# A change to a kernel

A Trainium2 kernel in Tile for eight cores. Each change is traced through the code before it is run; then its result is given, and at the end why.

## The reference

~~~python
import numpy as np
import jax
import jax.numpy as jnp
def _softmax(x, axis=-1):
    return jax.nn.softmax(x, axis=axis)
def _gelu(x):
    return jax.nn.gelu(x, approximate=True)
def _silu(x):
    return jax.nn.silu(x)
def _sigmoid(x):
    return jax.nn.sigmoid(x)
def _layernorm(x, axis=-1, eps=1e-5):
    m = jnp.mean(x, axis=axis, keepdims=True)
    v = jnp.var(x, axis=axis, keepdims=True)
    return (x - m) / jnp.sqrt(v + eps)
def _scatter_add(tgt, idx, src, axis=0):
    return tgt.at[idx].add(src)
def _segment_sum(src, seg, n):
    return jax.ops.segment_sum(src, seg, n)
kernel_name = 'mk_metaformer_d1_conv_nchw256_f18715'
def setup_float32(seed: int = 0):
    np.random.seed(seed)
    _w = jnp.asarray
    def _rec_inputs():
        import jax
        import jax.numpy as jnp
        _gk = jax.random.key(0)
        x = -0.000929 + 1 * jax.random.normal(jax.random.fold_in(_gk, 1), (1, 256, 64, 64), jnp.float32)
        return x
    x = _rec_inputs()
    def _L0_conv_setup():
        import jax, jax.numpy as jnp
        import numpy as np
        N_FEAT = 256
        NUM_HEADS = 8
        EPS = 1e-12
        def _l2norm(t):
            n = jnp.linalg.norm(t, axis=-1, keepdims=True)
            return t / jnp.maximum(n, EPS)
        key = jax.random.key(0)
        k1, k2, k3 = jax.random.split(key, 3)
        b, c, h, w = (1, N_FEAT, 64, 64)
        x = jax.random.normal(k1, (b, c, h, w), dtype=jnp.float32)
        w_qkv = jax.random.normal(k2, (3 * c, c), dtype=jnp.float32) * (1.0 / np.sqrt(c))
        w_proj = jax.random.normal(k3, (c, c), dtype=jnp.float32) * (1.0 / np.sqrt(c))
        temperature = jnp.ones((NUM_HEADS, 1, 1), dtype=jnp.float32)
        return {'x': x, 'w_qkv': w_qkv, 'w_proj': w_proj, 'temperature': temperature}
    _L0_conv_all = _L0_conv_setup()
    _L0_conv_in = {k: v for k, v in _L0_conv_all.items() if k in ('w_qkv', 'w_proj', 'temperature', )}
    del _L0_conv_all
    def _L0_ffn_setup():
        import jax, jax.numpy as jnp
        import numpy as np
        N_EXPERTS = 8
        TOP_K = 2
        key = jax.random.key(0)
        ks = jax.random.split(key, 5)
        B, T, C, E, H = (8, 2048, 256, 8, 682)
        scale = 1.0 / np.sqrt(C)
        return {'x': jax.random.normal(ks[0], (B, T, C), dtype=jnp.float32), 'router_w': jax.random.normal(ks[1], (E, C), dtype=jnp.float32) * scale, 'w1': jax.random.normal(ks[2], (E, H, C), dtype=jnp.float32) * scale, 'w2': jax.random.normal(ks[3], (E, C, H), dtype=jnp.float32) * (1.0 / np.sqrt(H)), 'w3': jax.random.normal(ks[4], (E, H, C), dtype=jnp.float32) * scale}
    _L0_ffn_all = _L0_ffn_setup()
    _L0_ffn_in = {k: v for k, v in _L0_ffn_all.items() if k in ('router_w', 'w1', 'w2', 'w3', )}
    del _L0_ffn_all
    return {
        "x": x,
        "L0_conv_w_qkv": _L0_conv_in["w_qkv"],
        "L0_conv_w_proj": _L0_conv_in["w_proj"],
        "L0_conv_temperature": _L0_conv_in["temperature"],
        "L0_ffn_router_w": _L0_ffn_in["router_w"],
        "L0_ffn_w1": _L0_ffn_in["w1"],
        "L0_ffn_w2": _L0_ffn_in["w2"],
        "L0_ffn_w3": _L0_ffn_in["w3"],
    }
def reference_float32(x, L0_conv_w_qkv, L0_conv_w_proj, L0_conv_temperature, L0_ffn_router_w, L0_ffn_w1, L0_ffn_w2, L0_ffn_w3):
    import jax
    import jax.numpy as jnp
    def _L0_conv_ref(x, w_qkv, w_proj, temperature):
        import jax, jax.numpy as jnp
        import numpy as np
        N_FEAT = 256
        NUM_HEADS = 8
        EPS = 1e-12
        def _l2norm(t):
            n = jnp.linalg.norm(t, axis=-1, keepdims=True)
            return t / jnp.maximum(n, EPS)
        b, c, h, w = x.shape
        heads = temperature.shape[0]
        d = c // heads
        hw = h * w
        xf = x.reshape(b, c, hw)
        qkv = jnp.einsum('oc,bcs->bos', w_qkv, xf)
        qkv = qkv.reshape(b, 3, heads, d, hw)
        q, k, v = (qkv[:, 0], qkv[:, 1], qkv[:, 2])
        q = jnp.swapaxes(q, -2, -1)
        k = jnp.swapaxes(k, -2, -1)
        v = jnp.swapaxes(v, -2, -1)
        q = _l2norm(q)
        k = _l2norm(k)
        attn = jnp.einsum('bhsd,bhtd->bhst', q, k) * temperature[None]
        attn = jax.nn.softmax(attn, axis=-1)
        out = jnp.einsum('bhst,bhtd->bhsd', attn, v)
        out = out.transpose(0, 2, 1, 3).reshape(b, c, h, w)
        out = jnp.einsum('oc,bchw->bohw', w_proj, out)
        return out
    def _L0_ffn_ref(x, router_w, w1, w2, w3):
        import jax, jax.numpy as jnp
        import numpy as np
        N_EXPERTS = 8
        TOP_K = 2
        B, T, C = x.shape
        flat = x.reshape(-1, C)
        logits = flat @ router_w.T
        probs = jax.nn.softmax(logits, axis=-1)
        topk_probs, topk_idx = jax.lax.top_k(probs, TOP_K)
        topk_probs = topk_probs / (jnp.sum(topk_probs, axis=-1, keepdims=True) + 1e-09)
        onehot = jax.nn.one_hot(topk_idx, N_EXPERTS, dtype=flat.dtype)
        gates = jnp.einsum('nk,nke->ne', topk_probs, onehot)
        h1 = jnp.einsum('nc,ehc->neh', flat, w1)
        h3 = jnp.einsum('nc,ehc->neh', flat, w3)
        h = jax.nn.silu(h1) * h3
        y = jnp.einsum('neh,ech->nec', h, w2)
        out = jnp.einsum('ne,nec->nc', gates, y)
        return out.reshape(B, T, C)
    def _gn(v, G=32, eps=1e-5):
        B_, C_, H_, W_ = v.shape
        g = v.reshape(B_, G, C_ // G, H_, W_)
        m = jnp.mean(g, axis=(2, 3, 4), keepdims=True)
        s = jnp.var(g, axis=(2, 3, 4), keepdims=True)
        return ((g - m) / jnp.sqrt(s + eps)).reshape(v.shape)
    def _ln_c(v, eps=1e-6):
        m = jnp.mean(v, axis=1, keepdims=True)
        s = jnp.var(v, axis=1, keepdims=True)
        return (v - m) / jnp.sqrt(s + eps)
    def _ln_t(v, eps=1e-5):
        m = jnp.mean(v, axis=-1, keepdims=True)
        s = jnp.var(v, axis=-1, keepdims=True)
        return (v - m) / jnp.sqrt(s + eps)
    def _to_tokens(v):
        B_, C_, H_, W_ = v.shape
        return v.reshape(B_, C_, H_ * W_).transpose(0, 2, 1)
    def _from_tokens(t, like):
        B_, C_, H_, W_ = like.shape
        return t.transpose(0, 2, 1).reshape(B_, C_, H_, W_)
    x = x + _L0_conv_ref(_ln_c(x), L0_conv_w_qkv, L0_conv_w_proj, L0_conv_temperature)
    t = _to_tokens(x)
    t = t + _L0_ffn_ref(_ln_t(t), L0_ffn_router_w, L0_ffn_w1, L0_ffn_w2, L0_ffn_w3)
    x = _from_tokens(t, x)
    return x
_drawn_inputs = setup_float32
def setup_float32(seed=0):
    import zlib
    import numpy as np
    out = dict(_drawn_inputs(seed))
    spreads = {'L0_conv_temperature': (1.0, 0.2)}
    factors = {}
    for name, (base, spread) in spreads.items():
        noise = np.random.default_rng([zlib.crc32(name.encode()), seed]).standard_normal(out[name].shape)
        drawn = base * np.exp(spread * noise) if base else spread * noise
        out[name] = jnp.asarray(drawn.astype(out[name].dtype))
    for name, factor in factors.items():
        out[name] = (out[name] * factor).astype(out[name].dtype)
    return out
def setup_inputs():
    return {k: jnp.asarray(v).astype(jnp.bfloat16) for k, v in setup_float32(0).items()}
def reference(**inputs):
    out = reference_float32(**{k: v.astype(jnp.float32) for k, v in inputs.items()})
    return jax.tree.map(lambda v: v.astype(jnp.bfloat16), out)
~~~

## The kernel

This version passes the check below. Lines that stand in the diff are not repeated here, as marked.

~~~python
# ... lines 1 to 3 stand in the diff
from concourse.masks import make_identity
F32 = mybir.dt.float32
BF = mybir.dt.bfloat16
# ... lines 7 to 12 stand in the diff
NT = S // P
D = 32
E = 8
H = 682
HP = 768
# ... lines 18 to 26 stand in the diff
    nc = tc.nc
    x = ins["x"]
    w_qkv = ins["L0_conv_w_qkv"]
    w_proj = ins["L0_conv_w_proj"]
    temp = ins["L0_conv_temperature"]
    router = ins["L0_ffn_router_w"]
    w1, w2, w3 = ins["L0_ffn_w1"], ins["L0_ffn_w2"], ins["L0_ffn_w3"]
    out = outs[0]
    pid = nc.partition_id()
    x2 = x.rearrange("b c h w -> (b c) (h w)")
    xv = x2.rearrange("(k p) s -> p k s", p=P)
    xo = x2.rearrange("(k p) (j r) -> p k j r", p=P, r=256)
    ov = out.rearrange("b c h w -> (b c) (h w)").rearrange("(k p) (j r) -> p k j r", p=P, r=256)
    with (
        tc.sbuf_pool(name="const", bufs=1) as const,
# ... lines 42 to 192 stand in the diff
                    tp = ps_m.tile([P, 2, P], BF, name="m")
                    for o in range(2):
                        nc.tensor.transpose(tp[:, o, :], wp_nat[:, o, k * P:(k + 1) * P], ident[:])
                    nc.vector.tensor_copy(wpT[:, k, :], tp[:].rearrange("p o c -> p (o c)"))
                rn32 = small.tile([E, C], F32, name="rn32")
                nc.vector.tensor_copy(rn32[:], r_nat[:])
                tpr = ps_m.tile([P, 2, E], F32, name="m")
                for k in range(2):
                    nc.tensor.transpose(tpr[:, k, :], rn32[:, k * P:(k + 1) * P], ident32[0:E, 0:E])
                nc.vector.tensor_copy(rT[:], tpr[:])
                for wi, wn in enumerate((w1n, w3n)):
                    for k in range(2):
                        tp = ps_m.tile([P, HP], BF, name="m")
                        for t in range(HT):
                            nc.tensor.transpose(tp[:, t * P:(t + 1) * P], wn[:, t, k * P:(k + 1) * P], ident[:])
                        o = (wi * 2 + k) * HP
                        nc.vector.tensor_copy(wmine[:, o:o + HP], tp[:])
                for t0 in range(0, HT, 3):
                    tp = ps_m.tile([P, 3, C], BF, name="m")
                    for t in range(3):
                        for k in range(2):
                            nc.tensor.transpose(tp[:, t, k * P:(k + 1) * P], w2n[:, k, (t0 + t) * P:(t0 + t + 1) * P], ident[:])
                    o = 4 * HP + t0 * C
                    nc.vector.tensor_copy(wmine[:, o:o + 3 * C], tp[:].rearrange("p t c -> p (t c)"))
                with tc.collective(replica_groups=GROUPS, shared_outs=[wex[:]], sems=1) as cc:
# ... lines 218 to 313 stand in the diff
~~~

## The check

Each version is built for the chip and then run in the instruction-level simulator with its race detector on. The run must end, and the outputs must be finite and agree with the reference within bounds. A version can fail by a data race, a semaphore race, a deadlock, NaN or inf, wrong values, a read of memory that it has not written, or a refusal by the build. The simulator fills memory that was never written with NaN and refuses most reads of bytes that still belong to an earlier tile. Tile gives a tile its slot at its first write; tiles of one tag take their slots in the order in which the code first writes them, while other ready work may be reordered; a deadlock over slots is found when the kernel is built. The race detector takes semaphore waits and drains, with what follows from them, as order. Queue order serves between TensorE's matmuls and transposes, except in the row-tile case below; on another engine it does not order a compute instruction's write after an earlier compute instruction's read, whatever the distance. It also counts as data races, when nothing orders them, two engines on one PSUM bank and 32-partition quadrant, reads included; two matmuls from different row tiles of one tiling mode into one bank and quadrant; and two Pool instructions in which different Q7 cores both read or both write the same 16 partitions, the cores being counted from each operand's start partition. A wait on an engine's compute instruction covers its earlier compute instructions. Most reads of SBUF or PSUM bytes last written under another tensor's name are refused, padding included.

## Change 1, to the kernel above

~~~diff
--- before.py
+++ after.py
@@ -1,3 +1,4 @@
+import numpy as np
 import concourse.bass as bass
 import concourse.tile as tile
 from concourse import mybir
@@ -7,6 +8,7 @@
 ALU = mybir.AluOpType
 ACT = mybir.ActivationFunctionType
 AX = mybir.AxisListType
+ONE2 = float(np.frombuffer(np.uint32(0x3F803F80).tobytes(), np.float32)[0])
 P = 128
 C = 256
 S = 4096
@@ -18,9 +20,8 @@
 HT = HP // P
 WF = 4 * HP + HT * C
 GROUPS = [list(range(8))]
-NCH = 4
-JJ = 16 // NCH
-SC = JJ * 256
+CHUNKS = (4, 4, 4, 3, 1)
+GT = 8
 def input_shard_spec():
     return {}
 def kernel(tc, ins, outs):
@@ -42,151 +43,180 @@
         tc.sbuf_pool(name="big", bufs=1) as big,
         tc.sbuf_pool(name="work", bufs=2) as work,
         tc.sbuf_pool(name="small", bufs=2) as small,
+        tc.sbuf_pool(name="pt", bufs=4) as ptp,
+        tc.psum_pool(name="ps_s", bufs=2) as ps_s,
+        tc.psum_pool(name="ps_av", bufs=1) as ps_av,
+        tc.psum_pool(name="ps_h", bufs=2) as ps_h,
+        tc.psum_pool(name="ps_m", bufs=1) as ps_m,
     ):
-        x_sb = big.tile([P, 2, S], BF, name="x_sb")
-        wq_nat = const.tile([96, C], BF, name="wq_nat")
-        for i in range(3):
-            nc.scalar.dma_start(out=wq_nat[i * 32:(i + 1) * 32, :], in_=w_qkv[bass.ds(pid * 32 + i * 256, 32), :])
-        for g in range(4):
-            nc.sync.dma_start(out=x_sb[:, :, g * 1024:(g + 1) * 1024], in_=xv[:, :, g * 1024:(g + 1) * 1024])
-        t_sb = const.tile([P, 1], BF, name="t_sb")
-        nc.gpsimd.dma_start(out=t_sb[:], in_=temp.rearrange("h a b -> h (a b)")[bass.ds(pid, 1), :].broadcast_to([P, 1]))
-        wp_nat = const.tile([P, 2, C], BF, name="wp_nat")
-        nc.scalar.dma_start(out=wp_nat[:], in_=w_proj.rearrange("(k p) c -> p k c", p=P))
-        r_nat = const.tile([E, C], BF, name="r_nat")
-        nc.scalar.dma_start(out=r_nat[:], in_=router[:, :])
+        qx = big.tile([P, S], BF, name="qx")
+        kx = big.tile([P, S], BF, name="kx")
+        vx = big.tile([P, NT, 33], BF, name="vx")
+        wmine = big.tile([P, WF], BF, name="wmine")
         w1n = big.tile([P, HT, C], BF, name="w1n")
         w3n = big.tile([P, HT, C], BF, name="w3n")
         w2n = big.tile([P, 2, HP], BF, name="w2n")
-        HM = 5 * P
-        for wn, w in ((w1n, w1), (w3n, w3)):
-            nc.gpsimd.memset(wn[:, 5, :], 0.0)
-            wsel = w[bass.ds(pid, 1), :, :]
-            nc.sync.dma_start(out=wn[:, 0:5, :], in_=wsel[:, 0:HM, :].rearrange("e (t p) c -> p (e t) c", p=P))
-            nc.sync.dma_start(out=wn[0:H - HM, 5, :], in_=wsel[:, HM:H, :].rearrange("e h c -> (e h) c"))
-        nc.gpsimd.memset(w2n[:, :, H:HP], 0.0)
-        nc.sync.dma_start(out=w2n[:, :, 0:H], in_=w2[bass.ds(pid, 1), :, :].rearrange("e (k p) h -> p (e k) h", p=P))
         xown = big.tile([P, 2, 16, D], BF, name="xown")
-        for k in range(2):
-            nc.scalar.dma_start(out=xown[:, k, :, :], in_=xo[:, k, :, bass.ds(pid * D, D)])
+        ht = big.tile([P, 2, HP], BF, name="ht")
+        wq_nat = const.tile([96, C], BF, name="wq_nat")
+        t_sb = const.tile([P, 1], BF, name="t_sb")
+        tf = const.tile([P, 1], F32, name="tf")
+        wp_nat = const.tile([P, 2, C], BF, name="wp_nat")
+        r_nat = const.tile([E, C], BF, name="r_nat")
         ident = const.tile([P, P], BF, name="ident")
-        make_identity(nc, ident[:])
         ident32 = const.tile([P, P], F32, name="ident32")
-        make_identity(nc, ident32[:])
-        mhalf = const.tile([P, 1], F32, name="mhalf")
-        nc.gpsimd.memset(mhalf[:], -0.5)
-        wall = big.tile([P, 2, 97], BF, name="wall")
+        mhalf = const.tile([P, 3 * GT], F32, name="mhalf")
+        wall = const.tile([P, 2, 97], BF, name="wall")
         onesc = const.tile([P, 1], BF, name="onesc")
-        nc.vector.memset(onesc[:], 1.0)
-        nc.vector.memset(wall[:, :, 96:97], 1.0)
-        qx = big.tile([P, S], BF, name="qx")
-        kx = big.tile([P, S], BF, name="kx")
-        vx = big.tile([P, NT, 33], BF, name="vx")
-        nc.gpsimd.memset(qx[32:64, :], 0.0)
-        nc.gpsimd.memset(qx[64:128, :], 0.0)
-        nc.gpsimd.memset(kx[32:64, :], 0.0)
-        nc.gpsimd.memset(kx[64:128, :], 0.0)
-        nc.gpsimd.memset(kx[32:33, :], 1.0)
-        nc.gpsimd.memset(vx[:, :, 32:33], 1.0)
-        xsq = big.tile([P, 2, S], BF, name="xsq")
+        warm = const.tile([P, 512], BF, name="warm")
+        dum = const.tile([P, 1], F32, name="dum")
         wpT = const.tile([P, 2, C], BF, name="wpT")
         rT = const.tile([P, 2, E], F32, name="rT")
-        wmine = big.tile([P, WF], BF, name="wmine")
-        wex = big.tile([P, E, WF], BF, name="wex")
-        recv = big.tile([P, NCH, E, 2 * JJ * D], BF, name="recv")
-        tf = const.tile([P, 1], F32, name="tf")
-        nc.vector.tensor_copy(tf[:], t_sb[:])
-        with tc.psum_pool(name="pp", bufs=2) as pp:
+        sel4 = const.tile([P, 2, E], F32, name="sel4")
+        fold = const.tile([P, D], F32, name="fold")
+        with tc.sbuf_pool(name="xp", bufs=1) as xp:
+            x_sb = xp.tile([P, 2, S], BF, name="x_sb")
+            xsq = xp.tile([P, 2, S], BF, name="xsq")
+            for i in range(3):
+                nc.scalar.dma_start(out=wq_nat[i * 32:(i + 1) * 32, :], in_=w_qkv[bass.ds(pid * 32 + i * 256, 32), :])
+            cuts = (0, 1024, 2048, 3072, 3584, 4096)
+            for lo, hi in zip(cuts[:-1], cuts[1:]):
+                nc.sync.dma_start(out=x_sb[:, :, lo:hi], in_=xv[:, :, lo:hi])
+            make_identity(nc, ident[:])
+            nc.gpsimd.dma_start(out=t_sb[:], in_=temp.rearrange("h a b -> h (a b)")[bass.ds(pid, 1), :].broadcast_to([P, 1]))
+            nc.sync.dma_start(out=wp_nat[:], in_=w_proj.rearrange("(k p) c -> p k c", p=P))
+            nc.sync.dma_start(out=r_nat[:], in_=router[:, :])
+            HM = 5 * P
+            for wn, w in ((w1n, w1), (w3n, w3)):
+                wsel = w[bass.ds(pid, 1), :, :]
+                nc.sync.dma_start(out=wn[:, 0:5, :], in_=wsel[:, 0:HM, :].rearrange("e (t p) c -> p (e t) c", p=P))
+                nc.sync.dma_start(out=wn[0:H - HM, 5, :], in_=wsel[:, HM:H, :].rearrange("e h c -> (e h) c"))
+            nc.sync.dma_start(out=w2n[:, :, 0:H], in_=w2[bass.ds(pid, 1), :, :].rearrange("e (k p) h -> p (e k) h", p=P))
+            for k in range(2):
+                nc.sync.dma_start(out=xown[:, k, :, :], in_=xo[:, k, :, bass.ds(pid * D, D)])
+            nc.vector.memset(warm[:], 0.0)
+            nc.vector.memset(dum[:], 1.0)
+            nc.vector.memset(onesc[:], 1.0)
+            nc.vector.memset(wall[:, :, 96:97], 1.0)
+            nc.vector.memset(vx[:, :, 32:33], 1.0)
+            nc.scalar.activation(dum[:], dum[:], ACT.Sqrt)
+            nc.gpsimd.memset(mhalf[:], -0.5)
+            for r in (slice(32, 64), slice(64, 128)):
+                nc.gpsimd.memset(qx[r, :].bitcast(F32), 0.0)
+                nc.vector.memset(kx[r, :].bitcast(F32), 0.0)
+            nc.gpsimd.memset(kx[32:33, :].bitcast(F32), ONE2)
+            wps = ps_m.tile([P, 512], F32, name="m")
+            for i in range(16):
+                nc.tensor.matmul(wps[:], lhsT=warm[:, 0:P], rhs=warm[:], start=True, stop=True)
             wsum = small.tile([96, 1], F32, name="wsum")
             nc.vector.reduce_sum(wsum[:], wq_nat[:], axis=AX.X)
             wmean = small.tile([96, 1], F32, name="wmean")
             nc.vector.tensor_scalar(out=wmean[:], in0=wsum[:], scalar1=1.0 / C, scalar2=None, op0=ALU.mult)
             wcen = small.tile([96, C], BF, name="wcen")
             nc.vector.tensor_scalar(out=wcen[:], in0=wq_nat[:], scalar1=wmean[:], scalar2=None, op0=ALU.subtract)
+            wtp = ps_av.tile([P, 2, 96], BF, name="wtp", tag="av")
             for k in range(2):
-                tp = pp.tile([P, 512], BF, name="tp", tag="tq")
-                nc.tensor.transpose(tp[:, 0:96], wcen[:, k * P:(k + 1) * P], ident[0:96, 0:96])
-                nc.vector.tensor_copy(wall[:, k, 0:96], tp[:, 0:96])
-            NG = 4
-            TG = NT // NG
-            for g in range(NG):
-                sl = slice(g * 1024, (g + 1) * 1024)
-                nc.vector.tensor_tensor(out=xsq[:, 0, sl], in0=x_sb[:, 0, sl], in1=x_sb[:, 0, sl], op=ALU.mult)
-                nc.scalar.activation(xsq[:, 1, sl], x_sb[:, 1, sl], ACT.Square)
-                ps = pp.tile([P, 2, 4, 128], F32, name="qkv")
-                for i in range(TG):
-                    t = g * TG + i
-                    o = ps[:, i // 4, i % 4, :]
-                    ts = slice(t * P, (t + 1) * P)
-                    for k in range(2):
-                        nc.tensor.matmul(o[:, 0:97], lhsT=x_sb[:, k, ts], rhs=wall[:, k, :], start=(k == 0 and i % 4 == 0), stop=(k == 1), skip_group_check=True)
-                    for k in range(2):
-                        nc.tensor.matmul(o[:, 97:98], lhsT=xsq[:, k, ts], rhs=onesc[:], start=False, stop=(k == 1), skip_group_check=True)
-                pv = ps.rearrange("p a b f -> p (a b) f")
-                st = small.tile([P, 3, TG], F32, name="st")
-                sqt = work.tile([P, TG, 64], F32, name="sqt")
-                nc.scalar.activation(sqt[:], pv[:, :, 0:64], ACT.Square)
-                nc.vector.reduce_sum(st[:, 1:3, :].rearrange("p a t -> p t a"), sqt[:].rearrange("p t (a d) -> p t a d", a=2), axis=AX.X)
-                sm = small.tile([P, TG, 2], F32, name="sm")
-                nc.vector.tensor_scalar(out=sm[:], in0=pv[:, :, 96:98], scalar1=1.0 / C, scalar2=None, op0=ALU.mult)
-                m2 = small.tile([P, TG], F32, name="m2")
+                nc.tensor.transpose(wtp[:, k, :], wcen[:, k * P:(k + 1) * P], ident[0:96, 0:96])
+            nc.vector.tensor_copy(wall[:, :, 0:96], wtp[:])
+            nc.vector.tensor_copy(tf[:], t_sb[:])
+            for lo, hi in zip(cuts[:-1], cuts[1:]):
+                nc.vector.tensor_tensor(out=xsq[:, 0, lo:hi], in0=x_sb[:, 0, lo:hi], in1=x_sb[:, 0, lo:hi], op=ALU.mult)
+                nc.scalar.activation(xsq[:, 1, lo:hi], x_sb[:, 1, lo:hi], ACT.Square)
+            xr = x_sb[:].rearrange("p k (h c j) -> p k j h c", j=16, h=2)
+            xqr = xsq[:].rearrange("p k (h c j) -> p k j h c", j=16, h=2)
+            def qkv_group(g):
+                tl = slice(g * GT, (g + 1) * GT)
+                gp = [ps_h.tile([P, 4, P], F32, name="h") for _ in range(2)]
+                sqt = work.tile([P, GT, 2, 32], F32, name="sqt")
+                n2 = small.tile([P, GT, 2], F32, name="n2")
+                sm = small.tile([P, GT, 2], F32, name="sm")
+                for b in range(2):
+                    bl = slice(b * 4, b * 4 + 4)
+                    for i in range(4):
+                        t = g * GT + b * 4 + i
+                        for k in range(2):
+                            nc.tensor.matmul(gp[b][:, i, 0:97], lhsT=xr[:, k, t // 2, t % 2, :], rhs=wall[:, k, :], start=(k == 0 and i == 0), stop=(k == 1), skip_group_check=True)
+                        for k in range(2):
+                            nc.tensor.matmul(gp[b][:, i, 97:98], lhsT=xqr[:, k, t // 2, t % 2, :], rhs=onesc[:], start=False, stop=(k == 1), skip_group_check=True)
+                    nc.scalar.activation(sqt[:, bl, :, :], gp[b][:, :, 0:64].rearrange("p i (a d) -> p i a d", a=2), ACT.Square)
+                    nc.vector.tensor_scalar(out=sm[:, bl, :], in0=gp[b][:, :, 96:98], scalar1=1.0 / C, scalar2=None, op0=ALU.mult)
+                    nc.vector.reduce_sum(n2[:, bl, :], sqt[:, bl, :, :], axis=AX.X)
+                m2 = small.tile([P, GT], F32, name="m2")
                 nc.vector.tensor_tensor(out=m2[:], in0=sm[:, :, 0], in1=sm[:, :, 0], op=ALU.mult)
-                var = small.tile([P, TG], F32, name="var")
+                var = small.tile([P, GT], F32, name="var")
                 nc.vector.tensor_tensor(out=var[:], in0=sm[:, :, 1], in1=m2[:], op=ALU.subtract)
-                nc.vector.tensor_scalar(out=var[:], in0=var[:], scalar1=0.0, scalar2=1e-6, op0=ALU.max, op1=ALU.add)
-                nc.vector.reciprocal(st[:, 0, :], var[:])
-                sr = small.tile([P, 3, TG], F32, name="sr")
-                nc.scalar.activation(sr[:], st[:], ACT.Sqrt)
-                nf = small.tile([P, 2, TG], F32, name="nf")
+                nf = small.tile([P, GT, 3], F32, name="nf")
+                nc.vector.tensor_scalar(out=nf[:, :, 2], in0=var[:], scalar1=0.0, scalar2=1e-6, op0=ALU.max, op1=ALU.add)
+                nc.vector.scalar_tensor_tensor(out=nf[:, :, 0:2], in0=nf[:, :, 2:3].broadcast_to([P, GT, 2]), scalar=1e-24, in1=n2[:], op0=ALU.mult, op1=ALU.max)
+                f = small.tile([P, GT, 3], F32, name="f")
+                if g == 0:
+                    rf = small.tile([P, GT, 3], F32, name="rf")
+                    nc.vector.reciprocal(rf[:], nf[:])
+                    nc.scalar.activation(f[:], rf[:], ACT.Sqrt)
+                    nc.scalar.activation(dum[:], f[:, 0, 0:1], ACT.Exp, scale=0.0)
+                else:
+                    nc.gpsimd.tensor_tensor(out=f[:].rearrange("p i a -> p (i a)"), in0=nf[:].rearrange("p i a -> p (i a)"), in1=mhalf[:], op=ALU.pow)
+                qk = work.tile([P, 2, GT, 32], BF, name="qk")
                 for a in range(2):
-                    nc.vector.tensor_tensor(out=nf[:, a, :], in0=sr[:, 1 + a, :], in1=sr[:, 0, :], op=ALU.mult)
-                nc.vector.tensor_scalar(out=nf[:], in0=nf[:], scalar1=1e-12, scalar2=None, op0=ALU.max)
-                rf = small.tile([P, 2, TG], F32, name="rf")
-                nc.vector.reciprocal(rf[:], nf[:])
-                fq = small.tile([P, 2, TG], F32, name="fq")
-                nc.vector.scalar_tensor_tensor(out=fq[:, 0, :], in0=rf[:, 0, :], scalar=tf[:], in1=sr[:, 0, :], op0=ALU.mult, op1=ALU.mult)
-                nc.vector.tensor_tensor(out=fq[:, 1, :], in0=rf[:, 1, :], in1=sr[:, 0, :], op=ALU.mult)
-                qk = work.tile([P, TG, 64], BF, name="qk")
-                for a in range(2):
-                    nc.vector.tensor_tensor(out=qk[:, :, a * 32:(a + 1) * 32], in0=pv[:, :, a * 32:(a + 1) * 32],
-                                            in1=fq[:, a, :].unsqueeze(2).broadcast_to([P, TG, 32]), op=ALU.mult)
-                nc.vector.tensor_tensor(out=vx[:, g * TG:(g + 1) * TG, 0:32], in0=pv[:, :, 64:96],
-                                        in1=sr[:, 0, :].unsqueeze(2).broadcast_to([P, TG, 32]), op=ALU.mult)
-                tq = pp.tile([32, 1024], BF, name="tq", tag="tq")
-                tk = pp.tile([32, 1024], BF, name="tk")
-                for i in range(TG):
-                    nc.tensor.transpose(tq[:, i * P:(i + 1) * P], qk[:, i, 0:32], ident[:])
-                    nc.tensor.transpose(tk[:, i * P:(i + 1) * P], qk[:, i, 32:64], ident[:])
-                nc.vector.tensor_copy(
-                    qx[0:32, :].rearrange("d (j c) -> d c j", j=16)[:, g * 64:(g + 1) * 64, :],
-                    tq[:].rearrange("d (c j) -> d c j", j=16))
-                nc.scalar.copy(kx[0:32, sl], tk[:])
-        with (
-            tc.psum_pool(name="ps_s", bufs=2) as ps_s,
-            tc.psum_pool(name="ps_av", bufs=1) as ps_av,
-            tc.psum_pool(name="ps_h", bufs=1) as ps_h,
-            tc.psum_pool(name="ps_m", bufs=1) as ps_m,
-            tc.sbuf_pool(name="pt", bufs=4) as ptp,
-        ):
-            def attention(cb):
-                av = ps_av.tile([P, 2 * JJ, 33], F32, name="av")
-                for t in range(NT):
-                    sp = ps_s.tile([P, SC], F32, name="sp")
-                    for hh in range(SC // 512):
-                        o = cb * SC + hh * 512
-                        nc.tensor.matmul(sp[:, hh * 512:(hh + 1) * 512], lhsT=kx[:, t * P:(t + 1) * P], rhs=qx[:, o:o + 512], start=True, stop=True)
-                    pt = ptp.tile([P, SC], BF, name="pt")
+                    for b in range(2):
+                        bl = slice(b * 4, b * 4 + 4)
+                        nc.vector.tensor_tensor(out=qk[:, a, bl, :], in0=gp[b][:, :, a * 32:a * 32 + 32], in1=f[:, bl, a:a + 1].broadcast_to([P, 4, 32]), op=ALU.mult)
+                tq = ps_m.tile([P, GT * P], BF, name="m")
+                for i in range(GT):
+                    nc.tensor.transpose(tq[0:32, i * P:(i + 1) * P], qk[:, 0, i, :], ident[:])
+                cl = slice(g * GT * P, (g + 1) * GT * P)
+                if g == 0:
+                    nc.scalar.activation(qx[0:32, cl], tq[0:32, :], ACT.Copy, scale=tf[0:32])
+                    tk = ps_av.tile([P, GT * P], BF, name="tk", tag="av")
+                else:
+                    nc.vector.tensor_scalar(out=qx[0:32, cl], in0=tq[0:32, :], scalar1=tf[0:32], scalar2=None, op0=ALU.mult)
+                    tk = ps_m.tile([P, GT * P], BF, name="m")
+                for i in range(GT):
+                    nc.tensor.transpose(tk[0:32, i * P:(i + 1) * P], qk[:, 1, i, :], ident[:])
+                nc.vector.tensor_copy(kx[0:32, cl], tk[0:32, :])
+                for b in range(2):
+                    bl = slice(b * 4, b * 4 + 4)
+                    nc.vector.tensor_tensor(out=vx[:, g * GT + b * 4:g * GT + b * 4 + 4, 0:32], in0=gp[b][:, :, 64:96], in1=f[:, bl, 2:3].broadcast_to([P, 4, 32]), op=ALU.mult)
+            for g in range(NT // GT):
+                qkv_group(g)
+        make_identity(nc, ident32[:])
+        for wn in (w1n, w3n):
+            nc.gpsimd.memset(wn[:, 5, :], 0.0)
+        nc.gpsimd.memset(w2n[:, :, H:HP], 0.0)
+        nc.gpsimd.memset(sel4[:], 0.0)
+        for q in range(2):
+            for i in range(4):
+                nc.gpsimd.memset(sel4[i * 32:(i + 1) * 32, q, 4 * q + i:4 * q + i + 1], 0.5)
+        nc.gpsimd.tensor_tensor(out=fold[:], in0=ident32[:, 0:32], in1=ident32[:, 32:64], op=ALU.add)
+        nc.gpsimd.tensor_tensor(out=fold[:], in0=fold[:], in1=ident32[:, 64:96], op=ALU.add)
+        nc.gpsimd.tensor_tensor(out=fold[:], in0=fold[:], in1=ident32[:, 96:128], op=ALU.add)
+        nc.gpsimd.memset(ht[:, :, H:HP], 0.0)
+        with tc.sbuf_pool(name="big2", bufs=1) as big2:
+            wex = big2.tile([P, E, WF], BF, name="wex")
+            def attention(j0, nr):
+                sc = nr * 256
+                tb = max(1, 1024 // sc)
+                av = ps_av.tile([P, 2 * nr, 33], F32, name="av")
+                for t in range(0, NT, tb):
+                    sp = ps_s.tile([P, tb, sc], F32, name="sp")
+                    for b in range(tb):
+                        for h0 in range(0, sc, 512):
+                            w = min(512, sc - h0)
+                            o = j0 * 256 + h0
+                            nc.tensor.matmul(sp[:, b, h0:h0 + w], lhsT=kx[:, (t + b) * P:(t + b + 1) * P], rhs=qx[:, o:o + w], start=True, stop=True)
+                    pt = ptp.tile([P, tb, sc], BF, name="pt")
                     nc.scalar.activation(pt[:], sp[:], ACT.Exp)
-                    for s in range(2 * JJ):
-                        nc.tensor.matmul(av[:, s, :], lhsT=pt[:, s * P:(s + 1) * P], rhs=vx[:, t, :],
-                                         start=(t == 0 and s == 0), stop=(t == NT - 1), skip_group_check=True)
-                rc = small.tile([P, 2 * JJ], F32, name="rc")
+                    for b in range(tb):
+                        for s in range(2 * nr):
+                            nc.tensor.matmul(av[:, s, :], lhsT=pt[:, b, s * P:(s + 1) * P], rhs=vx[:, t + b, :],
+                                             start=(t + b == 0 and s == 0), stop=(t + b == NT - 1), skip_group_check=True)
+                rc = small.tile([P, 2 * nr], F32, name="rc")
                 nc.vector.reciprocal(rc[:], av[:, :, 32])
-                a_sb = work.tile([P, 2, JJ, D], BF, name="a_sb")
+                a_sb = work.tile([P, 2, nr, D], BF, name="a_sb")
                 for half in range(2):
                     nc.vector.tensor_tensor(
                         out=a_sb[:, half, :, :], in0=av[:].rearrange("p (j h) d -> p j h d", h=2)[:, :, half, 0:32],
-                        in1=rc[:].rearrange("p (j h) -> p j h", h=2)[:, :, half].unsqueeze(2).broadcast_to([P, JJ, 32]), op=ALU.mult)
+                        in1=rc[:].rearrange("p (j h) -> p j h", h=2)[:, :, half].unsqueeze(2).broadcast_to([P, nr, 32]), op=ALU.mult)
                 return a_sb
             def weights_prep():
                 for k in range(2):
@@ -218,96 +248,163 @@
                     (sem,) = cc.sems
                     inc = cc.remote_dma_broadcast_einops(wex[:], wmine[:], remote_sem=sem, repeat="R p f -> S p R f")
                     cc.wait_inc(sem, inc, acquire=[wex[:]])
-            def ffn(cb, a_sb):
-                tok = slice(cb * JJ, (cb + 1) * JJ)
-                x1 = ps_m.tile([P, C], F32, name="m")
+            def norm_route(pm, tag, lhs_a, lhs_x, n, x1name):
+                def pt_(shape, dt=F32):
+                    return pm.tile(shape, dt, name="m", tag=tag)
+                x1 = pt_([P, C])
                 for half in range(2):
-                    nc.tensor.matmul(x1[:], lhsT=a_sb[:, half, :, :].rearrange("p j d -> p (j d)"), rhs=wpT[:, half, :], start=(half == 0), stop=False, skip_group_check=True)
-                for k in range(2):
-                    nc.tensor.matmul(x1[:, k * P:(k + 1) * P], lhsT=xown[:, k, tok, :].rearrange("p j d -> p (j d)"), rhs=ident[:], start=False, stop=(k == 1), skip_group_check=True)
+                    nc.tensor.matmul(x1[0:n, :], lhsT=lhs_a(half), rhs=wpT[:, half, :], start=(half == 0), stop=False, skip_group_check=True)
+                for k in range(2):
+                    nc.tensor.matmul(x1[0:n, k * P:(k + 1) * P], lhsT=lhs_x(k), rhs=ident[:], start=False, stop=(k == 1), skip_group_check=True)
                 bs = small.tile([P, 6], F32, name="bs")
-                nc.vector.bn_stats(bs[:], x1[:])
+                nc.vector.bn_stats(bs[0:n], x1[0:n, :])
                 mv = small.tile([P, 2], F32, name="mv")
-                nc.vector.bn_aggr(mv[:], bs[:])
-                acc = work.tile([P, C], F32, name="acc")
-                nc.vector.tensor_copy(acc[:], x1[:])
+                nc.vector.bn_aggr(mv[0:n], bs[0:n])
+                acc = work.tile([P, C], F32, name=x1name)
+                nc.vector.tensor_copy(acc[0:n], x1[0:n, :])
                 ve = small.tile([P, 1], F32, name="ve")
-                nc.vector.tensor_scalar(out=ve[:], in0=mv[:, 1:2], scalar1=1e-5, scalar2=None, op0=ALU.add)
+                nc.vector.tensor_scalar(out=ve[0:n], in0=mv[0:n, 1:2], scalar1=1e-5, scalar2=None, op0=ALU.add)
                 rs = small.tile([P, 1], F32, name="rs")
-                nc.gpsimd.tensor_tensor(out=rs[:], in0=ve[:], in1=mhalf[:], op=ALU.pow)
+                nc.gpsimd.tensor_tensor(out=rs[0:n], in0=ve[0:n], in1=mhalf[0:n, 0:1], op=ALU.pow)
                 tt = work.tile([P, C], F32, name="tt")
-                nc.vector.tensor_scalar(out=tt[:], in0=acc[:], scalar1=mv[:, 0:1], scalar2=rs[:], op0=ALU.subtract, op1=ALU.mult)
-                tps = ps_m.tile([P, 2, P], F32, name="m")
-                for k in range(2):
-                    nc.tensor.transpose(tps[:, k, :], tt[:, k * P:(k + 1) * P], ident32[:])
+                nc.vector.tensor_scalar(out=tt[0:n], in0=acc[0:n], scalar1=mv[0:n, 0:1], scalar2=rs[0:n], op0=ALU.subtract, op1=ALU.mult)
+                tps = pt_([P, 2, P])
+                for k in range(2):
+                    nc.tensor.transpose(tps[:, k, 0:n], tt[0:n, k * P:(k + 1) * P], ident32[0:n, 0:n])
                 tc32 = work.tile([P, 2, P], F32, name="tc32")
-                nc.vector.tensor_copy(tc32[:], tps[:])
+                nc.vector.tensor_copy(tc32[:, :, 0:n], tps[:, :, 0:n])
                 tcb = work.tile([P, 2, P], BF, name="tcb")
-                nc.vector.tensor_copy(tcb[:], tc32[:])
-                lg = ps_m.tile([P, E], F32, name="m")
-                for k in range(2):
-                    nc.tensor.matmul(lg[:], lhsT=tc32[:, k, :], rhs=rT[:, k, :], start=(k == 0), stop=(k == 1))
+                nc.vector.tensor_copy(tcb[:, :, 0:n], tc32[:, :, 0:n])
+                lg = pt_([P, E])
+                for k in range(2):
+                    nc.tensor.matmul(lg[0:n], lhsT=tc32[:, k, 0:n], rhs=rT[:, k, :], start=(k == 0), stop=(k == 1))
                 l = small.tile([P, E], F32, name="l")
-                nc.vector.tensor_copy(l[:], lg[:])
+                nc.vector.tensor_copy(l[0:n], lg[0:n])
                 mx = small.tile([P, 8], F32, name="mx")
-                nc.vector.max(mx[:], l[:])
+                nc.vector.max(mx[0:n], l[0:n])
                 ls = small.tile([P, E], F32, name="ls")
-                nc.vector.tensor_scalar(out=ls[:], in0=l[:], scalar1=mx[:, 0:1], scalar2=None, op0=ALU.subtract)
+                nc.vector.tensor_scalar(out=ls[0:n], in0=l[0:n], scalar1=mx[0:n, 0:1], scalar2=None, op0=ALU.subtract)
                 ex = small.tile([P, E], F32, name="ex")
                 zz = small.tile([P, 1], F32, name="zz")
-                nc.scalar.activation(ex[:], ls[:], ACT.Exp, accum_out=zz[:])
+                nc.scalar.activation(ex[0:n], ls[0:n], ACT.Exp, accum_out=zz[0:n])
                 em = small.tile([P, E], F32, name="em")
                 s2 = small.tile([P, 1], F32, name="s2")
-                nc.vector.scalar_tensor_tensor(out=em[:], in0=l[:], scalar=mx[:, 1:2], in1=ex[:], op0=ALU.is_ge, op1=ALU.mult, accum_out=s2[:])
+                nc.vector.scalar_tensor_tensor(out=em[0:n], in0=l[0:n], scalar=mx[0:n, 1:2], in1=ex[0:n], op0=ALU.is_ge, op1=ALU.mult, accum_out=s2[0:n])
                 den = small.tile([P, 1], F32, name="den")
-                nc.vector.scalar_tensor_tensor(out=den[:], in0=zz[:], scalar=1e-9, in1=s2[:], op0=ALU.mult, op1=ALU.add)
+                nc.vector.scalar_tensor_tensor(out=den[0:n], in0=zz[0:n], scalar=1e-9, in1=s2[0:n], op0=ALU.mult, op1=ALU.add)
                 rd = small.tile([P, 1], F32, name="rd")
-                nc.vector.reciprocal(rd[:], den[:])
+                nc.vector.reciprocal(rd[0:n], den[0:n])
                 gt = small.tile([P, E], F32, name="gt")
-                nc.vector.tensor_scalar(out=gt[:], in0=em[:], scalar1=rd[:], scalar2=None, op0=ALU.mult)
+                nc.vector.tensor_scalar(out=gt[0:n], in0=em[0:n], scalar1=rd[0:n], scalar2=None, op0=ALU.mult)
+                return acc, tcb, gt
+            def ffn(j0, nr, a_sb):
+                tok = slice(j0, j0 + nr)
+                n = nr * D
+                acc, tcb, gt = norm_route(
+                    ps_m, "m", lambda half: a_sb[:, half, :, :].rearrange("p j d -> p (j d)"),
+                    lambda k: xown[:, k, tok, :].rearrange("p j d -> p (j d)"), n, "acc")
+                ti = 2 if n > 64 else 3
                 for e in range(E):
                     y = ps_m.tile([P, C], F32, name="m")
-                    for hf in range(2):
-                        h1 = ps_h.tile([P, 3, P], F32, name="h1")
-                        h3 = ps_h.tile([P, 3, P], F32, name="h3")
-                        for i in range(3):
-                            hs = (hf * 3 + i) * P
+                    for t0 in range(0, HT, ti):
+                        hh = ps_h.tile([P, 2, ti, n], F32, name="h")
+                        for a in range(2):
+                            for i in range(ti):
+                                for k in range(2):
+                                    o = (2 * a + k) * HP + (t0 + i) * P
+                                    nc.tensor.matmul(hh[:, a, i, :], lhsT=wex[:, e, o:o + P], rhs=tcb[:, k, 0:n], start=(k == 0), stop=(k == 1))
+                        th = work.tile([P, ti, n], F32, name="th")
+                        nc.scalar.activation(th[:], hh[:, 0, :, :], ACT.Tanh, scale=0.5)
+                        u = work.tile([P, ti, n], F32, name="u")
+                        nc.vector.scalar_tensor_tensor(out=u[:], in0=th[:], scalar=1.0, in1=hh[:, 0, :, :], op0=ALU.add, op1=ALU.mult)
+                        hT = work.tile([P, ti, n], BF, name="hT", bufs=3)
+                        nc.vector.scalar_tensor_tensor(out=hT[:], in0=u[:], scalar=0.5, in1=hh[:, 1, :, :], op0=ALU.mult, op1=ALU.mult)
+                        for i in range(ti):
+                            o = 4 * HP + (t0 + i) * C
+                            nc.tensor.matmul(y[0:n, :], lhsT=hT[:, i, :], rhs=wex[:, e, o:o + C], start=(t0 + i == 0), stop=(t0 + i == HT - 1))
+                    nc.vector.scalar_tensor_tensor(out=acc[0:n], in0=y[0:n, :], scalar=gt[0:n, e:e + 1], in1=acc[0:n], op0=ALU.mult, op1=ALU.add)
+                fo = ps_m.tile([P, 2, n], F32, name="m")
+                for k in range(2):
+                    nc.tensor.transpose(fo[:, k, :], acc[0:n, k * P:(k + 1) * P], ident32[0:n, 0:n])
+                osb = work.tile([P, 2 * n], BF, name="osb")
+                nc.vector.tensor_copy(osb[:], fo[:].rearrange("p k t -> p (k t)"))
+                recv = work.tile([P, E, 2 * n], BF, name="recv")
+                with tc.collective(replica_groups=GROUPS, shared_outs=[recv[:]], sems=1) as cc:
+                    (sem,) = cc.sems
+                    inc = cc.remote_dma_broadcast_einops(recv[:], osb[:], remote_sem=sem, repeat="R p f -> S p R f")
+                    cc.wait_inc(sem, inc, acquire=[recv[:]])
+                fin = work.tile([P, 2, nr, E, D], BF, name="fin")
+                for k in range(2):
+                    nc.gpsimd.tensor_copy(fin[:, k, :, :, :], recv[:].rearrange("p r (k j d) -> p k j r d", k=2, j=nr)[:, k, :, :, :])
+                nc.sync.dma_start(out=ov[:, :, tok, :], in_=fin[:].rearrange("p k j r d -> p k j (r d)"))
+            def ffn_tail(j, a_sb):
+                a4 = work.tile([P, 2, 4, D], BF, name="a4")
+                x4 = work.tile([P, 2, 4, D], BF, name="x4")
+                for k in range(2):
+                    nc.vector.tensor_copy(x4[:, k, :, :], xown[:, k, j, :].unsqueeze(1).broadcast_to([P, 4, D]))
+                    nc.vector.tensor_copy(a4[:, k, :, :], a_sb[:, k, 0, :].unsqueeze(1).broadcast_to([P, 4, D]))
+                acc, tcb, gt = norm_route(
+                    ps_av, "av", lambda half: a4[:, half, :, :].rearrange("p i d -> p (i d)"),
+                    lambda k: x4[:, k, :, :].rearrange("p i d -> p (i d)"), P, "acct")
+                gm = small.tile([P, 2, E], F32, name="gm")
+                nc.vector.tensor_tensor(out=gm[:], in0=sel4[:], in1=gt[:].unsqueeze(1).broadcast_to([P, 2, E]), op=ALU.mult)
+                gs = small.tile([P, 2], F32, name="gs")
+                nc.vector.reduce_sum(gs[:], gm[:], axis=AX.X)
+                hts = []
+                for q in range(2):
+                    h1 = ps_s.tile([P, 1024], F32, name="h1t", tag="sp")
+                    h3 = ps_s.tile([P, 1024], F32, name="h3t", tag="sp")
+                    for hx, b in ((h1, 0), (h3, 2)):
+                        for n0, n1 in ((0, 512), (512, H)):
                             for k in range(2):
-                                o = k * HP + hs
-                                nc.tensor.matmul(h1[:, i, :], lhsT=wex[:, e, o:o + P], rhs=tcb[:, k, :], start=(k == 0), stop=(k == 1))
-                        for i in range(3):
-                            hs = (hf * 3 + i) * P
-                            for k in range(2):
-                                o = (2 + k) * HP + hs
-                                nc.tensor.matmul(h3[:, i, :], lhsT=wex[:, e, o:o + P], rhs=tcb[:, k, :], start=(k == 0), stop=(k == 1))
-                        th = work.tile([P, 3, P], F32, name="th")
-                        nc.scalar.activation(th[:], h1[:], ACT.Tanh, scale=0.5)
-                        u = work.tile([P, 3, P], F32, name="u")
-                        nc.vector.scalar_tensor_tensor(out=u[:], in0=th[:], scalar=1.0, in1=h1[:], op0=ALU.add, op1=ALU.mult)
-                        hT = work.tile([P, 3, P], BF, name="hT")
-                        nc.vector.scalar_tensor_tensor(out=hT[:], in0=u[:], scalar=0.5, in1=h3[:], op0=ALU.mult, op1=ALU.mult)
-                        for i in range(3):
-                            o = 4 * HP + (hf * 3 + i) * C
-                            nc.tensor.matmul(y[:], lhsT=hT[:, i, :], rhs=wex[:, e, o:o + C], start=(hf == 0 and i == 0), stop=(hf == 1 and i == 2))
-                    nc.vector.scalar_tensor_tensor(out=acc[:], in0=y[:], scalar=gt[:, e:e + 1], in1=acc[:], op0=ALU.mult, op1=ALU.add)
-                fo = ps_m.tile([P, 2, P], F32, name="m")
-                for k in range(2):
-                    nc.tensor.transpose(fo[:, k, :], acc[:, k * P:(k + 1) * P], ident32[:])
-                osb = work.tile([P, 2 * JJ * D], BF, name="osb")
-                nc.vector.tensor_copy(osb[:], fo[:].rearrange("p k t -> p (k t)"))
-                rv = recv[:, cb, :, :]
-                with tc.collective(replica_groups=GROUPS, shared_outs=[rv], sems=1) as cc:
+                                for i in range(4):
+                                    o = (b + k) * HP
+                                    nc.tensor.matmul(hx[i * D:(i + 1) * D, n0:n1], lhsT=tcb[:, k, 0:D], rhs=wex[:, 4 * q + i, o + n0:o + n1],
+                                                     start=(k == 0), stop=(k == 1), tile_position=(0, i * D))
+                    th = work.tile([P, H], F32, name="tht")
+                    nc.scalar.activation(th[:], h1[:, 0:H], ACT.Tanh, scale=0.5)
+                    u = work.tile([P, H], F32, name="ut")
+                    nc.vector.scalar_tensor_tensor(out=u[:], in0=th[:], scalar=1.0, in1=h1[:, 0:H], op0=ALU.add, op1=ALU.mult)
+                    nc.vector.scalar_tensor_tensor(out=ht[:, q, 0:H], in0=u[:], scalar=gs[:, q:q + 1], in1=h3[:, 0:H], op0=ALU.mult, op1=ALU.mult)
+                    hp = ps_h.tile([P, HT, P], BF, name="hp", tag="h")
+                    for t in range(HT):
+                        nc.tensor.transpose(hp[:, t, :], ht[:, q, t * P:(t + 1) * P], ident[:])
+                    hs = work.tile([P, HT, P], BF, name="hst")
+                    nc.vector.tensor_copy(hs[:], hp[:])
+                    hts.append(hs)
+                y = ps_av.tile([P, C], F32, name="m", tag="av")
+                for q in range(2):
+                    for t in range(HT):
+                        for i in range(4):
+                            o = 4 * HP + t * C
+                            nc.tensor.matmul(y[i * D:(i + 1) * D, :], lhsT=hts[q][:, t, i * D:(i + 1) * D], rhs=wex[:, 4 * q + i, o:o + C],
+                                             start=(q == 0 and t == 0), stop=(q == 1 and t == HT - 1), tile_position=(0, i * D))
+                ys = work.tile([P, C], F32, name="ys")
+                nc.vector.scalar_tensor_tensor(out=ys[:], in0=acc[:], scalar=0.25, in1=y[:], op0=ALU.mult, op1=ALU.add)
+                fo = ps_av.tile([P, C], F32, name="m", tag="av")
+                nc.tensor.matmul(fo[0:D, :], lhsT=fold[:], rhs=ys[:], start=True, stop=True)
+                osb = work.tile([D, C], BF, name="osbt")
+                nc.vector.tensor_copy(osb[:], fo[0:D, :])
+                recv = work.tile([D, E, C], BF, name="recvt")
+                with tc.collective(replica_groups=GROUPS, shared_outs=[recv[:]], sems=1) as cc:
                     (sem,) = cc.sems
-                    inc = cc.remote_dma_broadcast_einops(rv, osb[:], remote_sem=sem, repeat="R p f -> S p R f")
-                    cc.wait_inc(sem, inc, acquire=[rv])
-                fin = work.tile([P, 2, JJ, E, D], BF, name="fin")
-                for k in range(2):
-                    nc.gpsimd.tensor_copy(fin[:, k, :, :, :], rv.rearrange("p r (k j d) -> p k j r d", k=2, j=JJ)[:, k, :, :, :])
-                nc.sync.dma_start(out=ov[:, :, tok, :], in_=fin[:].rearrange("p k j r d -> p k j (r d)"))
-            prev = attention(0)
+                    inc = cc.remote_dma_broadcast_einops(recv[:], osb[:], remote_sem=sem, repeat="R p f -> S p R f")
+                    cc.wait_inc(sem, inc, acquire=[recv[:]])
+                ft = ps_av.tile([P, 2, E, D], BF, name="m", tag="av")
+                for k in range(2):
+                    for r in range(E):
+                        nc.tensor.transpose(ft[:, k, r, :], recv[:, r, k * P:(k + 1) * P], ident[0:D, 0:D])
+                fin = work.tile([P, 2, E * D], BF, name="fint")
+                nc.vector.tensor_copy(fin[:], ft[:].rearrange("p k r d -> p k (r d)"))
+                nc.sync.dma_start(out=ov[:, :, j, :], in_=fin[:])
+            j0s = [sum(CHUNKS[:i]) for i in range(len(CHUNKS))]
+            prev = attention(0, CHUNKS[0])
             weights_prep()
-            for cb in range(1, NCH):
-                nxt = attention(cb)
-                ffn(cb - 1, prev)
-                prev = nxt
-            ffn(NCH - 1, prev)
+            last = len(CHUNKS) - 1
+            for c in range(1, last + 1):
+                nxt = attention(j0s[c], CHUNKS[c])
+                if c < last:
+                    ffn(j0s[c - 1], CHUNKS[c - 1], prev)
+                    prev = nxt
+            ffn(j0s[last - 1], CHUNKS[last - 1], prev)
+            ffn_tail(j0s[last], nxt)
~~~

### Trace

1. Hunks in diff order.
   - Header: imports numpy, adds `ONE2`, `CHUNKS = (4, 4, 4, 3, 1)` and `GT = 8`; drops `NCH`, `JJ`, `SC`.
   - Setup: one set of PSUM pools for the whole kernel (`ps_s` 2, `ps_av` 1, `ps_h` 2, `ps_m` 1). `x_sb` and `xsq` move to a scoped pool `xp`. Loads are reordered, and the memsets of `w1n`, `w3n`, `w2n` and the making of `ident32` move below the `xp` block.
   - QKV: `qkv_group` reads tokens with stride 16; new norm factors `nf`, `f`.
   - `wex` goes to `big2`, opened after `xp` closes.
   - `attention(j0, nr)` has variable chunks.
   - `norm_route`, `ffn` and the new `ffn_tail` (tags `av`, `sp`, `h`); `recv` becomes a work tile.

2. PSUM space. `sp` is at most 1024 fp32 = 4 KiB, two banks, times 2 = 4 banks. `av`, `tk`, `wtp` and the tail tiles share one bank: the largest, `ft` [P,2,8,32] BF, is 1 KiB, and `av` [P,8,33] F32 is 1056 B. `ps_h`: `hh` with ti=2, n=128 is 2·2·128·4 = 2048 B, and n=96 gives 1536 B; 2 banks. `ps_m` takes 1. The total is 8 of 8, so it fits.

3. SBUF space. `big` is about 42.0 KB: `qx`, `kx` 8192 each, `wmine` 9216, `w1n`, `w3n`, `w2n`, `ht` 3072 each, `vx` 2112, `xown` 2048. `const` is near 5.5 KB and `pt` 8192. `work` is about 34.2 KB a buffer, doubled, plus the third `hT`, near 68.8 KB. `small` is near 5 KB and `wex` 8·4608·2 = 73728. The sum is near 203.5 KB against about 208 KiB, with more than 5 KiB to spare.

4. Token order. `xr` gives token h·2048 + c·16 + j for t = 2j+h, so position t·128+c equals j·256 + (h·128+c). That is the order the old rearranged copy gave `qx`. `kx` and `vx` use the same order, and softmax over keys ignores a common permutation. The first group (t=0: j=0, h=0) and the last tile (t=31: j=15, h=1) both agree. Closed.

5. Norm factors. `nf[:, :, 2]` = var+1e-6, and `nf[:, :, 0:2]` = max(1e-24·var, n2). The power -0.5 gives 1/max(|q|, 1e-12·std), which equals the old product of reciprocals. Group 0 takes reciprocal then Sqrt, later groups Pool pow, both from SBUF. Temperature enters at the copy of `tq`. Do the accumulations survive? `start=(k == 0 and i == 0)` clears each bank once; later columns find clear bits and overwrite, and k=1 adds, as the Trainium skill's PSUM page describes for groups sharing a bank. Closed.

6. Attention. nr=4: tb=1, two 512-wide matmuls. nr=3: sc=768, widths 512 and 256, so no bank is crossed. nr=1: sc=256, tb=4, t steps 0,4,…,28, and b=0,1 share a bank but each is one complete matmul. `stop` falls at t+b = 31. Closed.

7. Slots. With one `av` buffer, is there a cycle? Attention's `av` is read by `rc` and `a_sb` before the next one is written. In `ffn_tail` the order is x1, tps, lg, y, fo, ft, each fully read before the next first write. `h1t`/`h3t` take both `sp` slots and are freed by the `ht` write. In QKV, `gp` takes both `h` slots and is freed after `vx`. No cycle appears.

8. `wex` lies over the space of `xp`. Peers write it remotely, but it is named in `shared_outs`, and a collective carries ready signals that peers wait for, so the write follows the release of `x_sb` and `xsq`. `recv` reuses work slots under the same mechanism.

9. Tail. Column tiles write partitions i·32 to i·32+31, separate quadrants, with `start` per quadrant. `sel4` picks expert 4q+i with 0.5, matching (tanh+1)·h1·h3·0.5. `acc` is scaled by 0.25, and `fold` (ones where p%32 == d) sums four copies back to one. `ht` columns 682:768 are zeroed. `ft[:, k, r, :]` is [channel, d] for rank r, as `ov` needs. Closed.

10. Pool neighbours. `sel4[:]` is zeroed from partition 0, then blocks from partitions 32, 64 and 96 are rewritten, so different Q7 cores touch one 16-partition group. The writes overlap in bytes inside one tile, so Tile's write-after-write tracking gives an edge. Possible, not shown to fail.

11. The moved memsets. What was the order before? `nc.gpsimd.memset(wn[:, 5, :], 0.0)` came first, then `nc.sync.dma_start(out=wn[0:H - HM, 5, :], ...)`. HM = 640 and H = 682, so the DMA fills partitions 0 to 41 of tile row 5 with hidden rows 640..681, and the memset left zeros below. Now both DMAs stand in the `xp` block, and after it comes
   `for wn in (w1n, w3n): nc.gpsimd.memset(wn[:, 5, :], 0.0)`.
   It still covers all 128 partitions, including 0:42. Does anything load those rows again? No printed line writes `w1n` or `w3n` after it. Could the memset run early? Both write the same bytes, and Tile keeps write-after-write dependencies in code order, so the memset waits for the DMA and erases it.

12. Compare `w2n`: its memset covers only `H:HP`, columns the DMA leaves alone, so moving it is harmless. `weights_prep` runs after the memset and transposes `wn[:, t, ...]` for t = 0..5; at t=5 it reads zeros throughout. `wmine`, then `wex` on every core, hold zeros for hidden units 640..681 of w1 and w3 for all eight experts.

13. Size. With h1 = h3 = 0, 42 of 682 units contribute nothing. For random weights, the FFN output is off by about sqrt(42/682) ≈ 0.25 of its norm. With silu(h1)·h3 near 0.6 rms and gates near 0.7, the FFN is around 0.4, so the error is near 0.1 on outputs of about 1. That is far beyond bf16 rounding, at every token, and finite.

14. Weighing. The erased rows are certain on every schedule, since dependency order itself enforces the loss. The overlapping Pool memsets of step 10 are only a possibility and are covered by tracked dependencies. Nothing found stops the build or leaves bytes unwritten. The forecast is a run that ends with finite but wrong outputs.

Verdict before the run: it gives wrong values (chance of passing: 5 in 100).

### Result

The version gave wrong values.

~~~text
AssertionError: relative error 1.002790e-01 > 2e-2
assert 0.10027904371628694 < 0.02
~~~

## Trying a fix

Steps 11 to 13 found this fault. The message's 1.002790e-01 against 2e-2 matches their estimate near 0.1 for hidden rows 640 to 681 erased by the moved memset of `wn[:, 5, :]`. The repair tried here zeroes before the DMA; a memset from partition 42 would start off a quadrant boundary.

~~~diff
--- before.py
+++ after.py
@@ -89,4 +89,5 @@
             HM = 5 * P
             for wn, w in ((w1n, w1), (w3n, w3)):
+                nc.gpsimd.memset(wn[:, 5, :], 0.0)
                 wsel = w[bass.ds(pid, 1), :, :]
                 nc.sync.dma_start(out=wn[:, 0:5, :], in_=wsel[:, 0:HM, :].rearrange("e (t p) c -> p (e t) c", p=P))
@@ -181,6 +182,4 @@
                 qkv_group(g)
         make_identity(nc, ident32[:])
-        for wn in (w1n, w3n):
-            nc.gpsimd.memset(wn[:, 5, :], 0.0)
         nc.gpsimd.memset(w2n[:, :, H:HP], 0.0)
         nc.gpsimd.memset(sel4[:], 0.0)
~~~

With the memset traced first, the write-after-write dependency runs from it to the DMA, so partitions 0 to 41 keep the weights and 42 to 127 keep zeros. No tile or PSUM bank is added. The measured error agrees with this loss alone, and that run reached the comparison of values. The remaining risk is a smaller numeric fault hidden beneath it, or a race that the new order exposes between the Pool memsets. Chance of passing: 93 in 100.

The patched version passed the check.

The run confirms that zeroing before the load cures the fault; the patched version was not run on a chip. It gives up one part of the change: these two Pool memsets no longer come after the `xp` block, and the row-5 loads wait for them again. Neither hunk was run alone. No other place needs mending: the `w2n` memset keeps to `H:HP`.

## Why change 1 failed

The rule, from the code and the language's dependency tracking: of two ordered writes to the same bytes the later one stands. Before the change the zero-fill came first in the code, so the load overwrote it where there was data. A chip would be harmed too, since the loss lies in the program's ordered writes; not run there.

The trace in hindsight. The forecast was right, and by the real cause: step 11 decided it, with steps 12 and 13 carrying the zeros to the output. Step 2 is false at "the largest, `ft`": in that bank `tk`, [P, GT * P] in BF, takes 2048 B, the whole bank, and `av` with 1056 B also exceeds the 1024 B of `ft`; the count of 8 banks still holds. Step 10's doubt about the Pool memsets of `sel4` is settled for the simulator: the patched version keeps those lines and passed. Step 8 leaned on ready signals without quoting a line; the patched version keeps that reuse as well.

To carry over. When a zero-fill of padding is moved past the load it prepares for, check whether its range is only the padding or also the loaded bytes, as `wn[:, 5, :]` against `w2n[:, :, H:HP]` shows here.
